# A change to a kernel

A Trainium2 kernel in raw Bass. Each change is traced through the code before it is run; then its result is given, and at the end why.

## The inputs

From the reference program:

~~~python
kernel_name = 'mk_gnn_resnorm_d1_gnn_r8_b42399'
_drawn_inputs = setup_inputs
def setup_inputs(seed: int=0):
    np.random.seed(seed)
    _w = jnp.asarray
    def _rec_inputs():
        import jax
        import jax.numpy as jnp
        _gk = jax.random.key(seed)
        x = -0.000202 + 1 * jax.random.normal(jax.random.fold_in(_gk, 1), (12500, 128), jnp.float32)
        _s = jax.random.randint(jax.random.fold_in(_gk, 2), (200000,), 0, 12500, jnp.int32)
        _d = jax.random.randint(jax.random.fold_in(_gk, 3), (200000,), 0, 12500, jnp.int32)
        _loop = jnp.arange(12500, dtype=jnp.int32)
        src = jnp.concatenate([_s, _d, _loop])
        dst = jnp.concatenate([_d, _s, _loop])
        _o = jnp.argsort(dst, stable=True)
        src = src[_o]
        dst = dst[_o]
        return (x, src, dst)
    x, src, dst = _rec_inputs()
    def _L0_gnn_setup():
        import jax, jax.numpy as jnp
        import numpy as np
        N_NODES = 6250
        N_EDGES = 100000
        IN_FEAT = 128
        OUT_FEAT = 128
        key = jax.random.key(seed)
        ks = jax.random.split(key, 9)
        s = 1.0 / np.sqrt(IN_FEAT)
        return {'x': jax.random.normal(ks[0], (N_NODES, IN_FEAT), dtype=jnp.float32), 'src': jax.random.randint(ks[1], (N_EDGES,), 0, N_NODES), 'dst': jax.random.randint(ks[2], (N_EDGES,), 0, N_NODES), 'W1': jax.random.uniform(ks[3], (IN_FEAT, OUT_FEAT), jnp.float32, -s, s), 'b1': jax.random.uniform(ks[4], (OUT_FEAT,), jnp.float32, -s, s), 'W2': jax.random.uniform(ks[5], (OUT_FEAT, 1), jnp.float32, -s, s), 'b2': jax.random.uniform(ks[6], (1,), jnp.float32, -s, s), 'W4': jax.random.uniform(ks[7], (IN_FEAT, OUT_FEAT), jnp.float32, -s, s), 'b4': jax.random.uniform(ks[8], (OUT_FEAT,), jnp.float32, -s, s)}
    _L0_gnn_all = _L0_gnn_setup()
    _L0_gnn_in = {k: v for k, v in _L0_gnn_all.items() if k in ('W1', 'b1', 'W2', 'b2', 'W4', 'b4')}
    del _L0_gnn_all
    return {'x': x, 'src': src, 'dst': dst, 'L0_gnn_W1': _L0_gnn_in['W1'], 'L0_gnn_b1': _L0_gnn_in['b1'], 'L0_gnn_W2': _L0_gnn_in['W2'], 'L0_gnn_b2': _L0_gnn_in['b2'], 'L0_gnn_W4': _L0_gnn_in['W4'], 'L0_gnn_b4': _L0_gnn_in['b4']}
def setup_inputs(seed=0):
    import zlib
    import numpy as np
    out = dict(_drawn_inputs(seed))
    spreads = {}
    factors = {'L0_gnn_b1': 26.638}
    for name, (base, spread) in spreads.items():
        noise = np.random.default_rng([zlib.crc32(name.encode()), seed]).standard_normal(out[name].shape)
        drawn = base * np.exp(spread * noise) if base else spread * noise
        out[name] = jnp.asarray(drawn.astype(out[name].dtype))
    for name, factor in factors.items():
        out[name] = (out[name] * factor).astype(out[name].dtype)
    return out
~~~

## The kernel

This version passes the check below. Parts that the changes do not touch are left out, as marked.

~~~python
import concourse.bass as bass
from concourse import mybir
from contextlib import ExitStack
FP32 = mybir.dt.float32
BF16 = mybir.dt.bfloat16
I32 = mybir.dt.int32
ALU = mybir.AluOpType
ACT = mybir.ActivationFunctionType
AX = mybir.AxisListType
P = 128
F = 128
EPS = 1e-5
ROUND = 12582912.0
BT = 7
NB = 4
K = BT * NB
CHUNK = K * P
BATCH = BT * P
NEAR = 42
WK = 3 * NEAR
SW = F + 2
RB = 6
SLOTS = 4
DB = 2
HELD = 22
EARLY = 3
PACE = {10: 12, 13: 18, 16: 24}
PAIRS = (BT + 1) // 2
STEPS = 4
GT = 4
COLS = 8
BANKS = 7
STAGES = 4
GU = 4
ZR = 10
class Sizes:
    def __init__(self, nodes, edges):
        self.nodes, self.edges = nodes, edges
        self.chunks = edges // CHUNK
        self.batches = self.chunks * NB
        left = edges - self.chunks * CHUNK
        assert 0 < left <= BATCH
        self.left = left
        self.full_tiles = edges // P
        self.last_rows = edges - self.full_tiles * P
        assert 0 < self.last_rows < P
        self.tiles = self.full_tiles + 1
        self.tail_tiles = self.tiles - self.chunks * K
        self.last_base = nodes - P
        self.gp = max(n for n in range(1, P) if edges % (n * GU) == 0 and nodes % (n * GU) == 0)
        self.edge_turns = edges // (self.gp * GU)
        self.node_tiles = nodes // self.gp
        self.tp = max(n for n in range(1, P + 1) if nodes % (n * GT) == 0)
        self.each = nodes // self.tp
        self.groups = self.each // GT
        self.held = [(h + 1) * self.batches // (HELD + 1) for h in range(HELD)]
        assert min(b - a for a, b in zip([0] + self.held, self.held)) > PAIRS * STEPS and self.groups > 16
class Chain:
    def __init__(self, eng, sem, before):
        self.eng, self.sem, self.count = eng, sem, before
    def __call__(self, ins):
        ins.then_inc(self.sem, 1)
        self.count = self.count + 1
        self.eng.wait_ge(self.sem, self.count)
def wait(eng, sem, value):
    if value > 0:
        eng.wait_ge(sem, value)
def build(nc, x, src, dst, W1, b1, W2, b2, W4, b4, x_cols, x_turned, src_tiles, dst_tiles, firsts, out):
    z = Sizes(x.shape[0], src.shape[0])
    with ExitStack() as ctx:
        def sb(name, shape, dt=FP32):
            return ctx.enter_context(nc.sbuf_tensor(name, shape, dt))
        def ps(name, shape, dt=FP32):
            return ctx.enter_context(nc.psum_tensor(name, shape, dt))
        def sem(name):
            return ctx.enter_context(nc.semaphore(name))
        def sems(name, n):
            return [sem(f"{name}{i}") for i in range(n)]
        acc = nc.dram_tensor("acc", (z.nodes + P, F + 1), FP32, kind="Internal").ap()
        table = nc.dram_tensor("table", (z.nodes, 2 * F), FP32, kind="Internal").ap()
        parts_of = nc.dram_tensor("parts_of", (SLOTS, 3 * P, F), BF16, kind="Internal").ap()
# ... lines 82 to 94 left out
        before = sb("before", [P, P])
# ... lines 96 to 104 left out
        bad = sb("bad", [P, 1])
        arena = sb("arena", [P, RB * BT * 2 * F])
        gath = arena[:, :].rearrange("p (t f) -> p t f", f=2 * F)
        held_x = sb("held_x", [P, HELD * BT, F])
        held_u = sb("held_u", [P, BT, F])
        held_xT = sb("held_xT", [P, 2, P])
# ... lines 111 to 141 left out
        def in_arena(n):
            lo = taken[0]
            taken[0] = lo + n
            assert taken[0] <= RB * BT * 2 * F
            return arena[:, lo:lo + n]
        dst_at = in_arena(z.tiles).bitcast(I32)
        first_i = in_arena(z.batches + 1).bitcast(I32)
# ... lines 149 to 169 left out
        g_rows = in_arena(F + 1)
        g_acc = in_arena(F + 1)
        g_x = in_arena(F)
        g_xT = in_arena(P)
        g_lin = in_arena(F)
        g_mix = in_arena(F)
        ps_z = [ps(f"ps_z{n}", [P, 2 * GT, F]) for n in range(2)]
        ps_sum = ps("ps_sum", [P, 512])
        ps_win = ps("ps_win", [P, 512])
        ps_log = ps("ps_log", [P, 512])
        ps_hid = ps("ps_hid", [P, 512])
        ps_col = ps_win[:, 2 * F:2 * F + P]
        ps_group = [ps_z[0][:, 0:GT, :], ps_z[0][:, GT:2 * GT, :], ps_z[1][:, 0:GT, :], ps_z[1][:, GT:2 * GT, :]] + [
            bank[:, :].rearrange("p (t f) -> p t f", f=F) for bank in (ps_hid, ps_log, ps_sum)]
        ps_rel = [ps_z[n][:, 0:GT, :].rearrange("p t f -> p (t f)") for n in range(2)]
        def ps_wgt(g):
            lo = (g % 2) * BT
            return ps_log[:, lo:lo + tiles_of(g)]
        const_in = sem("const_in")
        w_in = sem("w_in")
        iota_done = sem("iota_done")
        const_chain = sem("const_chain")
        const_done = sem("const_done")
        src_in = sems("src_in", EARLY + 1)
        dst_in = sem("dst_in")
        first_in = sem("first_in")
        base_chain = sem("base_chain")
        base_ready = sem("base_ready")
        rel_ready = sem("rel_ready")
        col_placed = sem("col_placed")
        group_in = sems("group_in", COLS)
        turned = sem("turned")
        turn_copied = sem("turn_copied")
        table_out = sems("table_out", STAGES)
        window_in = sems("window_in", 3)
        win_ready = sem("win_ready")
        own_ready = sem("own_ready")
        win_read = sem("win_read")
        high_ready = sem("high_ready")
        rest_ready = sem("rest_ready")
        mid_ready = sem("mid_ready")
        low_ready = sem("low_ready")
        parts_out = sems("parts_out", 2)
        parts_in = sems("parts_in", 2 * NB)
        rows_of_dst_in = sems("rows_of_dst_in", 2)
        held_in = sem("held_in")
        heldT_ready = sem("heldT_ready")
        heldT_copied = sem("heldT_copied")
        held_u_ready = sem("held_u_ready")
        held_u_copied = sem("held_u_copied")
        x_copied = sem("x_copied")
        gathered = sems("gathered", RB)
        away_ready = sem("away_ready")
        hot_ready = sem("hot_ready")
        z_ready = sem("z_ready")
        z_read = sem("z_read")
        relu_ready = sem("relu_ready")
        logit_ready = sem("logit_ready")
        wgt_ready = sem("wgt_ready")
        wgt_col_ready = sem("wgt_col_ready")
        hot_en_ready = sem("hot_en_ready")
        scaled = sem("scaled")
        summed = sem("summed")
        sums_out = sem("sums_out")
        carry_ready = sem("carry_ready")
        rows_chain = sem("rows_chain")
        rows_done = sem("rows_done")
        norm_chain = sem("norm_chain")
        y_ready = sem("y_ready")
        y_out = sems("y_out", 2)
        judge_chain = sem("judge_chain")
        judged = sem("judged")
        total_ready = sem("total_ready")
        flag_chain = sem("flag_chain")
        flag_ready = sem("flag_ready")
        sp_gate = sem("sp_gate")
        act_gate = sem("act_gate")
        pool_gate = sem("pool_gate")
        dve_gate = sem("dve_gate")
        g_clear = sem("g_clear")
        g_cleared = sem("g_cleared")
        g_tile = sem("g_tile")
        g_ids_in = sems("g_ids_in", GU)
        g_x_in = sems("g_x_in", GU)
        g_added = sems("g_added", GU)
        g_node_in = sems("g_node_in", GU)
        g_node_out = sems("g_node_out", GU)
        (g_theta_ready, g_thetaT_ready, g_thetaT_copied, g_hid_ready, g_relu_ready, g_logit_ready,
         g_wgt_ready, g_terms_ready, g_dst_ready, g_spread, g_same_ready, g_to_ready, g_sum_ready,
         g_rows_ready, g_xT_ready, g_xT_copied, g_lin_ready, g_y_ready, g_chain, gn_chain) = [
            sem(name) for name in (
                "g_theta_ready", "g_thetaT_ready", "g_thetaT_copied", "g_hid_ready", "g_relu_ready",
                "g_logit_ready", "g_wgt_ready", "g_terms_ready", "g_dst_ready", "g_spread",
                "g_same_ready", "g_to_ready", "g_sum_ready", "g_rows_ready", "g_xT_ready",
                "g_xT_copied", "g_lin_ready", "g_y_ready", "g_chain", "gn_chain")]
        last_chunk = z.chunks - 1
        all_batches = z.batches + 1
        first_tiles = RB * BT
        def chunk_of(g):
            return min(g // NB, last_chunk)
        def chunk_and_place(g):
            return chunk_of(g), g - chunk_of(g) * NB
        def end_of(c):
            return all_batches if c == last_chunk else (c + 1) * NB
        def tiles_of(g):
            return z.tail_tiles if g == z.batches else BT
        held_no = {g: h for h, g in enumerate(z.held)}
        ringed = [g for g in range(all_batches) if g not in held_no]
        place = {g: n for n, g in enumerate(ringed)}
        def slot_of(g):
            return (place[g] % RB) * BT
        def landed(g):
            return 16 * (BT * (place[g] // RB) + tiles_of(g))
        def held_step(g):
            for h, at in enumerate(z.held):
                n = g - (z.held[h - 1] + 1 if h else 0)
                if g < at:
                    return (h, n // STEPS, n % STEPS) if 0 <= n < PAIRS * STEPS else None
            return None
        def pair(q):
            return range(2 * q, min(BT, 2 * q + 2))
        def wait_for_table(eng):
            for s in range(STAGES):
                eng.wait_ge(table_out[s], 16 * len(range(s, z.groups, STAGES)))
            eng.wait_ge(x_copied, 16 * z.groups)
        def by_chunk(a, k):
            return a[:, 0:z.chunks * k].rearrange("p (c k) -> p c k", k=k)
        def by_batch(a):
            return a[:, 0:z.chunks * K].rearrange("p (c k) -> p c k", k=BT)
        def spread_over(a, n, k):
            return a[:, 0:n].rearrange("p (c a) -> p c a", a=1).to_broadcast([P, n, k])
        def place_bases(dve):
            v = nc.vector
            link = Chain(dve, base_chain, 0)
            dve.wait_ge(first_in, 16)
            n, c = z.batches, z.chunks
            link(v.tensor_scalar(base_i[:, :], by_chunk(first_i, NB)[:, :, 0], z.last_base, None, ALU.min))
            v.tensor_tensor(by_chunk(near_off, NB), by_chunk(first_i, NB), spread_over(base_i, c, NB), ALU.subtract)
            link(v.tensor_tensor(near_off[:, n:n + 1], first_i[:, n:n + 1], base_i[:, c - 1:c], ALU.subtract))
            link(v.tensor_scalar(near_off[:, :], near_off[:, :], 0.0, float(P - NEAR), ALU.max, ALU.min))
            link(v.tensor_scalar(near_row[:, :], near_off[:, :], 3.0, None, ALU.mult))
            v.tensor_copy(base_f[:, :], base_i[:, :]).then_inc(base_ready, 1)
            dve.wait_ge(base_ready, 1)
            v.tensor_tensor(by_chunk(neg_ids, NB), by_chunk(near_off, NB), spread_over(base_f, c, NB), ALU.add)
            link(v.tensor_tensor(neg_ids[:, n:n + 1], near_off[:, n:n + 1], base_f[:, c - 1:c], ALU.add))
            v.tensor_scalar(neg_ids[:, :], neg_ids[:, :], node_no[:, :], -1.0, ALU.add, ALU.mult).then_inc(base_ready, 1)
            link(v.tensor_tensor(step[:, 1:c], base_f[:, 0:c - 1], base_f[:, 1:c], ALU.subtract))
        def place_rel(dve):
            v = nc.vector
            dve.wait_ge(dst_in, 16)
            lo = z.chunks * K
            v.tensor_tensor(by_chunk(rel, K), by_chunk(dst_at, K), spread_over(base_i, z.chunks, K), ALU.subtract)
            v.tensor_tensor(rel[:, lo:z.tiles], dst_at[:, lo:z.tiles],
                            base_i[:, last_chunk:z.chunks].to_broadcast([P, z.tiles - lo]), ALU.subtract)\
                .then_inc(rel_ready, 1)
            dve.wait_ge(rel_ready, 1)
        def in_table(a, k):
            return a.rearrange("(p i) f -> p i f", i=z.each)[:, k * GT:(k + 1) * GT, :]
        def load_group(sp, k):
            s = k % COLS
            sp.dma_start(group_cols[:, s, :, :], x_turned[:, k * GT:(k + 1) * GT, :]).then_inc(group_in[s], 16)
        def copy_x(sp, k):
            each = z.nodes // z.groups
            sp.dma_start(table[k * each:(k + 1) * each, F:2 * F], x[k * each:(k + 1) * each, :]).then_inc(x_copied, 16)
        def project_group(pe, k):
            s, bank = k % COLS, ps_group[k % BANKS]
            pe.wait_ge(group_in[s], 16 * (k // COLS + 1))
            wait(pe, turn_copied, k - BANKS + 1)
            for t in range(GT):
                last = nc.tensor.matmul(bank[0:z.tp, t, :], group_cols[:, s, t, :], w14[:, 0:F],
                                        start=True, stop=True)
            last.then_inc(turned, 1)
        def copy_group(act, k):
            s = k % STAGES
            act.wait_ge(turned, k + 1)
            wait(act, table_out[s], 16 * (k // STAGES))
            act.sem_inc(act_gate, 1)
            nc.scalar.copy(group_u[0:z.tp, s, :, :], ps_group[k % BANKS][0:z.tp, :, :]).then_inc(turn_copied, 1)
            act.wait_ge(turn_copied, k + 1)
            act.dma_start(in_table(table, k)[:, :, 0:F], group_u[0:z.tp, s, :, :]).then_inc(table_out[s], 16)
        def turn_held(pe, h, q):
            pe.wait_ge(held_in, 16 * BT * HELD)
            wait(pe, held_u_copied, h * PAIRS + q)
            for t, e in enumerate(pair(q)):
                last = nc.tensor.transpose(ps_hid[:, t * P:(t + 1) * P], held_x[:, h * BT + e, :], ident[:, :])
            last.then_inc(heldT_ready, 1)
        def copy_heldT(act, h, q):
            n = len(pair(q))
            act.wait_ge(heldT_ready, h * PAIRS + q + 1)
            wait(act, held_u_ready, h * PAIRS + q)
            nc.scalar.copy(held_xT[:, 0:n, :], ps_hid[:, 0:n * P].rearrange("p (t e) -> p t e", e=P))\
                .then_inc(heldT_copied, 1)
        def project_held(pe, h, q):
            pe.wait_ge(heldT_copied, h * PAIRS + q + 1)
            for t, e in enumerate(pair(q)):
                last = nc.tensor.matmul(ps_hid[:, (2 + t) * P:(3 + t) * P], held_xT[:, t, :], w14[:, 0:F],
                                        start=True, stop=True)
            last.then_inc(held_u_ready, 1)
        def copy_held(act, h, q):
            n = len(pair(q))
            act.wait_ge(held_u_ready, h * PAIRS + q + 1)
            if h:
                act.wait_ge(z_read, z.held[h - 1] + 1)
            nc.scalar.copy(held_u[:, 2 * q:2 * q + n, :],
                           ps_hid[:, 2 * P:(2 + n) * P].rearrange("p (t f) -> p t f", f=F)).then_inc(held_u_copied, 1)
        def load_parts(sp, g):
            buf = g % (2 * NB)
            row = sp.value_load(near_row[0:1, g:g + 1], min_val=0, max_val=3 * (P - NEAR))
            sp.dma_start(parts[0:WK, buf, :], parts_of[chunk_of(g) % SLOTS, bass.ds(row, WK), :])\
                .then_inc(parts_in[buf], 16)
        def store_parts(sp, c):
            sp.wait_ge(low_ready, c + 1)
            sp.sem_inc(sp_gate, 1)
            sp.dma_start(parts_of[c % SLOTS, :, :].rearrange("(p m) f -> p m f", m=3), stage[:, c % 2, :, :])\
                .then_inc(parts_out[c % 2], 16)
            sp.wait_ge(parts_out[c % 2], 16 * (c // 2 + 1))
            sp.sem_inc(sp_gate, 1)
            for g in range(c * NB, end_of(c)):
                load_parts(sp, g)
        def load_window(sp, c):
            base = sp.value_load(base_i[0:1, c:c + 1], min_val=0, max_val=z.last_base)
            sp.dma_start(winT[:, c % 2, :], x_cols[:, bass.ds(base, P)]).then_inc(window_in[c % 3], 16)
            sp.dma_start(window[:, c % 3, :], x[bass.ds(base, P), :]).then_inc(window_in[c % 3], 16)
        def store_result(sp, c):
            sp.wait_ge(y_ready, c + 1)
            if c:
                sp.wait_ge(y_out[(c - 1) % 2], 16 * ((c - 1) // 2 + 1))
            sp.sem_inc(sp_gate, 1)
            base = sp.value_load(base_i[0:1, c:c + 1], min_val=0, max_val=z.last_base)
            sp.dma_start(out[bass.ds(base, P), :], yout[:, c % 2, :]).then_inc(y_out[c % 2], 16)
        def load_src(sp, lo, hi, to):
            sp.dma_start(src_at[:, lo:hi], src_tiles[:, lo:hi]).then_inc(to, 16)
        def windows_sync(sp):
# ... lines 403 to 408 left out
            for k in range(COLS):
                load_group(sp, k)
            for h in range(EARLY + 1):
                lo = z.held[h - 1] * BT + BT if h else 0
                load_src(sp, lo, z.held[h] * BT if h < EARLY else z.tiles, src_in[EARLY])
            for to, what in ((w2[:, :], W2),
                             (b1_rows[:, :], b1.rearrange("(a o) -> a o", a=1).to_broadcast([P, F])),
                             (b4_rows[:, :], b4.rearrange("(a o) -> a o", a=1).to_broadcast([P, F])),
                             (w2_rows[:, :], W2.rearrange("f a -> a f").to_broadcast([P, F])),
                             (b1_col[:, :], b1.rearrange("(p a) -> p a", a=1)),
                             (b2_col[:, :], b2.rearrange("(a o) -> a o", a=1).to_broadcast([P, 1]))):
                sp.dma_start(to, what).then_inc(const_in, 16)
            sp.dma_start(dst_at[:, :], dst_tiles).then_inc(dst_in, 16)
            sp.wait_ge(base_ready, 1)
            sp.sem_inc(sp_gate, 1)
            load_window(sp, 0)
            for k in range(z.groups):
                copy_x(sp, k)
                if k + COLS < z.groups:
                    sp.wait_ge(turned, k + 1)
                    sp.sem_inc(sp_gate, 1)
                    load_group(sp, k + COLS)
            store_parts(sp, 0)
            for c in range(last_chunk + 1):
                if c < last_chunk:
                    wait(sp, rows_done, c - 1)
                    wait(sp, win_ready, c)
                    sp.sem_inc(sp_gate, 1)
                    load_window(sp, c + 1)
                    store_parts(sp, c + 1)
                if c:
                    store_result(sp, c - 1)
            store_result(sp, last_chunk)
            for q in range(2):
                sp.wait_ge(y_out[q], 16 * len(range(q, last_chunk + 1, 2)))
            sp.sem_inc(sp_gate, 1)
        def windows_gpsimd(pool):
            for h, g in enumerate(z.held):
                if h <= EARLY:
                    pool.wait_ge(src_in[h], 16 if h < EARLY else 16 * (EARLY + 1))
                    pool.sem_inc(pool_gate, 1)
                if h in PACE:
                    pool.wait_ge(turned, PACE[h])
                    pool.sem_inc(pool_gate, 1)
                for t in range(BT):
                    ids = bass.IndirectOffsetOnAxis(ap=src_at[:, g * BT + t:g * BT + t + 1], axis=0)
                    nc.gpsimd.indirect_dma_start(held_x[:, h * BT + t, :], None, x, ids).then_inc(held_in, 16)
            wait_for_table(pool)
            pool.wait_ge(judged, 1)
            pool.sem_inc(pool_gate, 1)
            for n, g in enumerate(ringed):
                if n >= RB:
                    pool.wait_ge(scaled, ringed[n - RB] + 1)
                    pool.sem_inc(pool_gate, 1)
                if n >= 3:
                    pool.wait_ge(z_ready, ringed[n - 3] + 1)
                    pool.sem_inc(pool_gate, 1)
                for t in range(tiles_of(g)):
                    ids = bass.IndirectOffsetOnAxis(ap=src_at[:, g * BT + t:g * BT + t + 1], axis=0)
                    nc.gpsimd.indirect_dma_start(gath[:, slot_of(g) + t, :], None, table, ids)\
                        .then_inc(gathered[place[g] % RB], 16)
        def windows_tensor(pe):
            def own_side(g):
                b, buf = g % 2, g % (2 * NB)
                wait(pe, relu_ready, g - 1)
                pe.wait_ge(parts_in[buf], 16 * (g // (2 * NB) + 1))
                pe.wait_ge(hot_ready, g + 1)
                for t in range(tiles_of(g)):
                    last = nc.tensor.matmul(ps_z[b][:, t, :], hot_ne[0:WK, b, t * P:(t + 1) * P],
                                            parts[0:WK, buf, :], start=True, stop=True)
                last.then_inc(z_ready, 1)
            def carry(c):
                pe.wait_ge(carry_ready, c)
                pe.wait_ge(sums_out, c)
                nc.tensor.matmul(ps_sum[:, 0:SW], carry_sel[:, c % 2, :], sums[:, :], start=True, stop=False)
            def add_up(g):
                b = g % 2
                stop = g + 1 == end_of(chunk_of(g))
                pe.wait_ge(hot_en_ready, g + 1)
                pe.wait_ge(scaled, g + 1)
                pe.wait_ge(wgt_col_ready, g + 1)
                for t in range(tiles_of(g)):
                    last = nc.tensor.matmul(ps_sum[:, 0:SW], hot_en[:, b, t, :], scaled_x[:, b, t, :],
                                            start=(g == 0 and t == 0), stop=(stop and t == tiles_of(g) - 1))
                last.then_inc(summed, 1)
            def project_window(c):
                pe.wait_ge(window_in[c % 3], 32 * (c // 3 + 1))
                wait(pe, win_read, c)
                nc.tensor.matmul(ps_win[:, 0:2 * F], winT[:, c % 2, :], w14[:, :], start=True, stop=True)\
                    .then_inc(win_ready, 1)
            pe.wait_ge(w_in, 16 * 2)
            for k in range(z.groups):
                project_group(pe, k)
                if k == z.groups // 2:
                    pe.wait_ge(col_placed, 1)
                    project_window(0)
            pe.wait_ge(turn_copied, z.groups)
            check_tensor(pe)
            own_side(0)
            for g in range(all_batches):
                c, j = chunk_and_place(g)
                if g + 1 < all_batches:
                    own_side(g + 1)
                if j == 0 and c < last_chunk:
                    pe.wait_ge(hot_en_ready, g + 1)
                    project_window(c + 1)
                if j == 0 and c:
                    carry(c)
                add_up(g)
                if held_step(g):
                    h, q, step_no = held_step(g)
                    if step_no == 0:
                        turn_held(pe, h, q)
                    if step_no == 2:
                        project_held(pe, h, q)
        def windows_scalar(act):
            def load_dst_rows(p):
                lo, hi = p * DB * BATCH, min(z.edges, (p + 1) * DB * BATCH)
                nc.scalar.dma_start(dst_rows[0:WK, p % 2, 0:hi - lo],
                                    dst[lo:hi].rearrange("(a e) -> a e", a=1).to_broadcast([WK, hi - lo]))\
                    .then_inc(rows_of_dst_in[p % 2], 16)
            def distance(g):
                b, p, lo = g % 2, g // DB, g % DB * BATCH
                n = tiles_of(g) * P if g < z.batches else z.left
                wait(act, hot_ready, g - 1)
                act.wait_ge(rows_of_dst_in[p % 2], 16 * (p // 2 + 1))
                nc.scalar.activation(away[0:WK, b, 0:n], dst_rows[0:WK, p % 2, lo:lo + n], ACT.Abs,
                                     bias=neg_ids[0:WK, g:g + 1]).then_inc(away_ready, 1)
            def one_hot(g):
                b = g % 2
                n = tiles_of(g) * P if g < z.batches else z.left
                wait(act, z_ready, g - 1)
                act.wait_ge(away_ready, g + 1)
                nc.scalar.activation(hot_ne[0:WK, b, 0:n], away[0:WK, b, 0:n], ACT.Relu, bias=ones_col[0:WK, :],
                                     scale=-1.0).then_inc(hot_ready, 1)
            def gate(g):
                b, n = g % 2, tiles_of(g)
                wait(act, summed, g - 1)
                act.wait_ge(logit_ready, g + 1)
                nc.scalar.activation(ps_wgt(g), logit[:, b, 0:n], ACT.Sigmoid, bias=b2_col[:, :])\
                    .then_inc(wgt_ready, 1)
                nc.scalar.activation(scaled_x[:, b, 0:n, F], logit[:, b, 0:n], ACT.Sigmoid, bias=b2_col[:, :])\
                    .then_inc(wgt_col_ready, 1)
            def high(c):
                act.wait_ge(own_ready, c + 1)
                wait(act, parts_out[c % 2], 16 * (c // 2))
                nc.scalar.copy(stage[:, c % 2, 0, :], own[:, :]).then_inc(high_ready, 1)
            def mid(c):
                act.wait_ge(rest_ready, c + 1)
                nc.scalar.copy(stage[:, c % 2, 1, :], rest[:, :]).then_inc(mid_ready, 1)
# ... lines 559 to 565 left out
                    mid(0)
            act.wait_ge(const_in, 16 * 6)
            act.wait_ge(base_ready, 2)
            for g in range(2):
                distance(g)
                one_hot(g)
            load_dst_rows(2)
            for g in range(all_batches):
                c, j = chunk_and_place(g)
                if j == 2 and c < last_chunk:
                    mid(c + 1)
                gate(g)
                if j == 1 and c < last_chunk:
                    high(c + 1)
                if g + 2 < all_batches:
                    distance(g + 2)
                    one_hot(g + 2)
                if g % DB == DB - 1 and (g + 3) // DB * DB + DB < all_batches:
                    load_dst_rows((g + 3) // DB + 1)
                if held_step(g):
                    h, q, step_no = held_step(g)
                    if step_no == 1:
                        copy_heldT(act, h, q)
                    if step_no == 3:
                        copy_held(act, h, q)
        def inverse_root(link):
            v = nc.vector
            link(v.tensor_scalar(var[:, :], mv[:, 1:2], EPS, None, ALU.add))
            v.tensor_scalar(neg_half[:, :], var[:, :], -0.5, None, ALU.mult)
            link(v.tensor_scalar(bits[:, :], var[:, :].bitcast(I32), 1, None, ALU.logical_shift_right))
            link(v.tensor_scalar(rstd[:, :].bitcast(I32), bits[:, :], -1.0, float(0x5F3759DF), ALU.mult, ALU.add))
            for _ in range(3):
                link(v.scalar_tensor_tensor(square[:, :], rstd[:, :], rstd[:, :], neg_half[:, :],
                                            ALU.mult, ALU.mult))
                link(v.scalar_tensor_tensor(rstd[:, :], square[:, :], 1.5, rstd[:, :], ALU.add, ALU.mult))
        ROWS, NORM = 4, 9
        def windows_vector(dve):
            v = nc.vector
            def difference(g):
                b, n = g % 2, tiles_of(g)
                dve.wait_ge(z_ready, g + 1)
                if g in held_no:
                    dve.wait_ge(held_u_copied, (held_no[g] + 1) * PAIRS)
                    u = held_u[:, 0:n, :]
                else:
                    dve.wait_ge(gathered[place[g] % RB], landed(g))
                    u = gath[:, slot_of(g):slot_of(g) + n, 0:F]
                v.tensor_tensor(ps_z[b][:, 0:n, :], ps_z[b][:, 0:n, :], u, ALU.subtract).then_inc(z_read, 1)
                dve.wait_ge(z_read, g + 1)
            def weigh(g):
                b, n = g % 2, tiles_of(g)
                wait(dve, logit_ready, g)
                v.scalar_tensor_tensor(diff[:, 0:n, :], ps_z[b][:, 0:n, :], 0.0,
                                       w2_rows[:, :].rearrange("p (a f) -> p a f", a=1).to_broadcast([P, n, F]),
                                       ALU.max, ALU.mult).then_inc(relu_ready, 1)
            def add_logit(g):
                b, n = g % 2, tiles_of(g)
                wait(dve, wgt_col_ready, g - 1)
                dve.wait_ge(relu_ready, g + 1)
                v.tensor_reduce(logit[:, b, 0:n], diff[:, 0:n, :], AX.X, ALU.add).then_inc(logit_ready, 1)
            def one_hot_rows(g):
                b, n, lo = g % 2, tiles_of(g), g * BT
                wait(dve, summed, g - 1)
                v.tensor_tensor(hot_en[:, b, 0:n, :],
                                ps_col.rearrange("p (a n) -> p a n", a=1).to_broadcast([P, n, P]),
                                rel[:, lo:lo + n].rearrange("p (t a) -> p t a", a=1).to_broadcast([P, n, P]),
                                ALU.is_equal).then_inc(hot_en_ready, 1)
            def scale_rows(g):
                b, n = g % 2, tiles_of(g)
                rows = held_x[:, held_no[g] * BT:held_no[g] * BT + n, :] if g in held_no else \
                    gath[:, slot_of(g):slot_of(g) + n, F:2 * F]
                dve.wait_ge(wgt_ready, g + 1)
                v.tensor_tensor(scaled_x[:, b, 0:n, 0:F], rows,
                                ps_wgt(g).rearrange("p (t a) -> p t a", a=1).to_broadcast([P, n, F]), ALU.mult)\
                    .then_inc(scaled, 1)
            def take_sums(c):
                dve.wait_ge(summed, end_of(c))
                v.tensor_copy(sums[:, :], ps_sum[:, 0:SW]).then_inc(sums_out, 1)
            def take_window(c):
                dve.wait_ge(win_ready, c + 1)
                wait(dve, low_ready, c)
                v.tensor_tensor(own[:, :], ps_win[:, 0:F], b1_rows[:, :], ALU.add).then_inc(own_ready, 1)
                wait(dve, rows_done, c - 2)
                v.tensor_tensor(lin[:, c % 3, :], ps_win[:, F:2 * F], b4_rows[:, :], ALU.add).then_inc(win_read, 1)
            def take_high(c):
                dve.wait_ge(high_ready, c + 1)
                v.tensor_tensor(rest[:, :], own[:, :], stage[:, c % 2, 0, :], ALU.subtract).then_inc(rest_ready, 1)
            def low(c):
                dve.wait_ge(mid_ready, c + 1)
                v.tensor_tensor(stage[:, c % 2, 2, :], rest[:, :], stage[:, c % 2, 1, :], ALU.subtract)\
                    .then_inc(low_ready, 1)
            def select_carry(c):
                v.tensor_scalar(carry_sel[:, c % 2, :], col_minus_row[:, :], step[:, c:c + 1], None,
                                ALU.is_equal).then_inc(carry_ready, 1)
            def finish_rows(c):
                link = Chain(dve, rows_chain, c * ROWS)
                dve.wait_ge(sums_out, c + 1)
                dve.wait_ge(win_read, c + 1)
                link(v.tensor_scalar(sw1[:, :], sums[:, F:F + 1], 1.0, None, ALU.add))
                link(v.scalar_tensor_tensor(mix[:, :], window[:, c % 3, :], sw1[:, :],
                                            sums[:, 0:F], ALU.mult, ALU.subtract))
# ... lines 667 to 669 left out
                link(v.bn_stats(stats[:, :], y[:, :]))
                dve.sem_inc(dve_gate, 1)
                link(v.bn_aggr(mv[:, :], stats[:, :]))
            def normalise(c):
                link = Chain(dve, norm_chain, c * NORM)
                inverse_root(link)
                dve.sem_inc(dve_gate, 1)
                wait(dve, y_out[c % 2], 16 * (c // 2))
                v.scalar_tensor_tensor(yout[:, c % 2, :], y[:, :], mv[:, 0:1], rstd[:, :].to_broadcast([P, F]),
                                       ALU.subtract, ALU.mult).then_inc(y_ready, 1)
            def judge(piece):
# ... lines 681 to 699 left out
                if piece == 3:
                    for w, (e, most) in enumerate(((0, P - 1.0), (2, P - 1.0), (3, NEAR - 1.0), (5, NEAR - 1.0), (6, 0.0))):
                        v.tensor_scalar(wrong[:, w:w + 1], extremes[:, e:e + 1], most, None, ALU.is_gt)
                    for w, (e, least) in enumerate(((1, 0.0), (2, 0.0), (4, 0.0), (5, 0.0), (7, -float(P)))):
                        v.tensor_scalar(wrong[:, 5 + w:6 + w], extremes[:, e:e + 1], least, None, ALU.is_lt)
                    v.tensor_scalar(wrong[:, 10:11], base_f[:, 0:1], 0.0, None, ALU.not_equal)
                    link(v.tensor_scalar(wrong[:, 11:12], base_f[:, last_chunk:z.chunks], float(z.last_base), None,
                                         ALU.not_equal))
                    v.tensor_reduce(bad[:, :], wrong[:, :], AX.X, ALU.add).then_inc(judged, 1)
# ... lines 709 to 742 left out
        JUDGE = (0, 2, 3, 4)
        def constants_gpsimd(pool):
            nc.gpsimd.iota(col_minus_row[:, :], [[1, P]], base=0, channel_multiplier=-1,
                           allow_small_or_imprecise_dtypes=True).then_inc(iota_done, 1)
            nc.gpsimd.iota(row_no[:, :], [[0, 1]], base=0, channel_multiplier=1,
                           allow_small_or_imprecise_dtypes=True).then_inc(iota_done, 1)
        def constants_vector(dve):
            v = nc.vector
            dve.wait_ge(iota_done, 2)
            link = Chain(dve, const_chain, 0)
            v.tensor_scalar(ident[:, :], col_minus_row[:, :], 0.0, None, ALU.is_equal)
            v.tensor_scalar(before[:, :], col_minus_row[:, :], 0.0, None, ALU.is_lt)
            v.tensor_scalar(ps_col, col_minus_row[:, :], row_no[:, :], None, ALU.add).then_inc(col_placed, 1)
            link(v.tensor_scalar(part_no[:, :], row_no[:, :], 1.0, 1.0 / 3.0, ALU.subtract, ALU.mult))
            link(v.tensor_scalar(node_no[:, :], part_no[:, :], ROUND, None, ALU.add))
            link(v.tensor_scalar(node_no[:, :], node_no[:, :], ROUND, None, ALU.subtract))
            v.memset(ones_col[:, :], 1.0)
            v.memset(scaled_x[:, :, :, F + 1:SW], 1.0)
            v.memset(hot_ne[:, :, :], 0.0)
            v.tensor_scalar(spare_row[:, :], row_no[:, :], float(z.nodes), None, ALU.add).then_inc(const_done, 1)
            dve.wait_ge(const_done, 1)
        def check_tensor(pe):
            pe.wait_ge(judged, 1)
            nc.tensor.matmul(ps_log[0:1, 0:1], bad[:, :], ones_col[:, :], start=True, stop=True)\
                .then_inc(total_ready, 1)
        def check_vector(dve):
            link = Chain(dve, flag_chain, 0)
            dve.wait_ge(total_ready, 1)
            link(nc.vector.tensor_scalar(flag_f[0:1, :], ps_log[0:1, 0:1], 1.0, None, ALU.min))
            nc.vector.tensor_copy(flag[0:1, :], flag_f[0:1, :]).then_inc(flag_ready, 1)
        G, tiles = z.gp, z.edge_turns * GU
        def edge_tiles(eng, tile):
            with eng.Fori(0, z.edge_turns) as i:
                for u in range(GU):
                    tile(i * GU + u, i, u)
        def node_tiles(eng, tile):
            with eng.Fori(0, z.node_tiles // GU) as i:
                for u in range(GU):
                    tile(i * GU + u, i, u)
        def general_sync(sp):
# ... lines 783 to 790 left out
            sp.wait_ge(g_cleared, 16 * (per // ZR + 1))
            sp.sem_inc(g_tile, 1)
            def edge(t, i, u):
                sp.wait_ge(g_tile, t + 1)
                sp.dma_start(g_src[0:G, :], src[bass.ds(t * G, G)].rearrange("(p a) -> p a", a=1))\
                    .then_inc(g_ids_in[u], 16)
                sp.dma_start(g_dst[0:G, :], dst[bass.ds(t * G, G)].rearrange("(p a) -> p a", a=1))\
                    .then_inc(g_ids_in[u], 16)
            def node(n, i, u):
                sp.dma_start(g_acc[0:G, :], acc[bass.ds(n * G, G), :]).then_inc(g_node_in[u], 16)
                sp.dma_start(g_x[0:G, :], x[bass.ds(n * G, G), :]).then_inc(g_node_in[u], 16)
                sp.wait_ge(g_y_ready, n + 1)
                sp.dma_start(out[bass.ds(n * G, G), :], yout[0:G, 0, :]).then_inc(g_node_out[u], 16)
                sp.wait_ge(g_node_out[u], 16 * (i + 1))
                sp.sem_inc(sp_gate, 1)
            edge_tiles(sp, edge)
            sp.wait_ge(g_tile, tiles + 1)
            node_tiles(sp, node)
        def general_gpsimd(pool):
            def edge(t, i, u):
                pool.wait_ge(g_ids_in[u], 32 * (i + 1))
                pool.sem_inc(pool_gate, 1)
                for to, ids in ((g_xs, g_src), (g_xd, g_dst)):
                    nc.gpsimd.indirect_dma_start(to[0:G, :], None, x,
                                                 bass.IndirectOffsetOnAxis(ap=ids[0:G, :], axis=0))\
                        .then_inc(g_x_in[u], 16)
                pool.wait_ge(g_rows_ready, t + 1)
                pool.sem_inc(pool_gate, 1)
                nc.gpsimd.indirect_dma_start(acc, bass.IndirectOffsetOnAxis(ap=g_to[0:G, :], axis=0),
                                             g_rows[0:G, :], None, compute_op=ALU.add)\
                    .then_inc(g_added[u], 16)
                pool.wait_ge(g_added[u], 16 * (i + 1))
                pool.sem_inc(g_tile, 1)
            edge_tiles(pool, edge)
        def general_tensor(pe):
            def edge(t, i, u):
# ... lines 827 to 842 left out
            def node(n, i, u):
                pe.wait_ge(g_node_in[u], 32 * (i + 1))
                nc.tensor.transpose(ps_rel[1][:, 0:G], g_x[0:G, :], ident[0:G, 0:G]).then_inc(g_xT_ready, 1)
                pe.wait_ge(g_xT_copied, n + 1)
                nc.tensor.matmul(ps_win[0:G, 0:F], g_xT[:, 0:G], w14[:, F:2 * F], start=True, stop=True)\
                    .then_inc(g_lin_ready, 1)
# ... lines 849 to 851 left out
            def edge(t, i, u):
                act.wait_ge(g_thetaT_ready, t + 1)
                nc.scalar.copy(g_thetaT[:, 0:G], ps_rel[1][:, 0:G]).then_inc(g_thetaT_copied, 1)
                act.wait_ge(g_hid_ready, t + 1)
                nc.scalar.activation(g_hidden[:, 0:G], ps_hid[:, 0:G], ACT.Relu, bias=b1_col[:, :])\
                    .then_inc(g_relu_ready, 1)
                act.wait_ge(g_logit_ready, t + 1)
                nc.scalar.activation(g_wgt[0:G, :], ps_log[0:G, 0:1], ACT.Sigmoid, bias=b2_col[0:G, :])\
                    .then_inc(g_wgt_ready, 1)
            def node(n, i, u):
                act.wait_ge(g_xT_ready, n + 1)
                nc.scalar.copy(g_xT[:, 0:G], ps_rel[1][:, 0:G]).then_inc(g_xT_copied, 1)
            edge_tiles(act, edge)
            node_tiles(act, node)
        def general_vector(dve):
            EDGE, NODE = 4, 14
# ... lines 868 to 871 left out
            def edge(t, i, u):
# ... lines 873 to 878 left out
                dve.wait_ge(g_spread, t + 1)
                v.tensor_scalar(g_same[0:G, 0:G], ps_rel[0][0:G, 0:G], g_dst_f[0:G, :], None, ALU.is_equal)\
                    .then_inc(g_same_ready, 1)
                dve.wait_ge(g_same_ready, t + 1)
# ... lines 883 to 889 left out
                dve.wait_ge(g_wgt_ready, t + 1)
                v.tensor_scalar(g_terms[0:G, 0:F], g_theta[0:G, :], g_wgt[0:G, :], None, ALU.mult)\
                    .then_inc(g_terms_ready, 1)
                dve.wait_ge(g_to_ready, t + 1)
                dve.wait_ge(g_sum_ready, t + 1)
                v.tensor_copy(g_rows[0:G, :], ps_sum[0:G, 0:F + 1]).then_inc(g_rows_ready, 1)
            def node(n, i, u):
# ... lines 897 to 903 left out
                link(v.bn_stats(stats[0:G, :], y[0:G, :]))
                dve.sem_inc(dve_gate, 1)
                link(v.bn_aggr(mv[0:G, :], stats[0:G, :]))
                inverse_root(link)
# ... lines 908 to 910 left out
            node_tiles(dve, node)
        def unless_placed(eng, general):
            eng.wait_ge(flag_ready, 1)
            asked = eng.value_load(flag[0:1, :], min_val=0, max_val=1)
            with eng.If(asked > 0):
                general(eng)
        block = ctx.enter_context(nc.Block())
        @block.sync
        def _(sp):
            windows_sync(sp)
            unless_placed(sp, general_sync)
        @block.gpsimd
        def _(pool):
            constants_gpsimd(pool)
            windows_gpsimd(pool)
            unless_placed(pool, general_gpsimd)
        @block.tensor
        def _(pe):
            pe.wait_ge(const_done, 1)
            windows_tensor(pe)
            unless_placed(pe, general_tensor)
        @block.scalar
        def _(act):
            act.wait_ge(const_done, 1)
            windows_scalar(act)
            unless_placed(act, general_scalar)
        @block.vector
        def _(dve):
            constants_vector(dve)
            windows_vector(dve)
            unless_placed(dve, general_vector)
_INS = ["x", "src", "dst", "L0_gnn_W1", "L0_gnn_b1", "L0_gnn_W2", "L0_gnn_b2", "L0_gnn_W4", "L0_gnn_b4"]
def lay_out(inputs):
# ... lines 944 to 953 left out
    arrays["in_firsts"] = _np.ascontiguousarray(dst[0::BATCH])
    return arrays
def kernel(**inputs):
    import concourse.bacc as _bacc
    from concourse import mybir as _mybir
    from concourse.bass_utils import run_bass_kernel_spmd as _run
    nc = _bacc.Bacc("TRN2", target_bir_lowering=False, num_devices=1)
    arrays = lay_out(inputs)
    args = [nc.dram_tensor(name, a.shape, _mybir.dt.from_np(a.dtype), kind="ExternalInput").ap()
            for name, a in arrays.items()]
    out = nc.dram_tensor("out", arrays["in_x"].shape, _mybir.dt.float32, kind="ExternalOutput").ap()
    build(nc, *args, out)
    r = _run(nc, [arrays], core_ids=[0])
    return r.results[0]["out"]
~~~

## The check

Each version is built for the chip and then run in the instruction-level simulator with its race detector on. The run must end, and the outputs must be finite and agree with the reference within bounds. A version can fail by a data race, a semaphore race, a deadlock, NaN or inf, wrong values, a read of memory that it has not written, or a refusal by the build. The simulator fills memory that was never written with NaN and refuses most reads of bytes that still belong to an earlier tile.

## Change 1, to the kernel above

~~~diff
--- before.py
+++ after.py
@@ -19,6 +19,7 @@
 NEAR = 42
 WK = 3 * NEAR
 SW = F + 2
+AHEAD = 3
 RB = 6
 SLOTS = 4
 DB = 2
@@ -280,6 +281,9 @@
             return (place[g] % RB) * BT
         def landed(g):
             return 16 * (BT * (place[g] // RB) + tiles_of(g))
+        ring_gathers = [(g, t) for g in ringed for t in range(tiles_of(g))]
+        def landed_so_far(g, t):
+            return 16 * (BT * (place[g] // RB) + t + 1)
         def held_step(g):
             for h, at in enumerate(z.held):
                 n = g - (z.held[h - 1] + 1 if h else 0)
@@ -451,6 +455,9 @@
                     pool.wait_ge(turned, PACE[h])
                     pool.sem_inc(pool_gate, 1)
                 for t in range(BT):
+                    if h * BT + t >= AHEAD:
+                        pool.wait_ge(held_in, 16 * (h * BT + t - AHEAD + 1))
+                        pool.sem_inc(pool_gate, 1)
                     ids = bass.IndirectOffsetOnAxis(ap=src_at[:, g * BT + t:g * BT + t + 1], axis=0)
                     nc.gpsimd.indirect_dma_start(held_x[:, h * BT + t, :], None, x, ids).then_inc(held_in, 16)
             wait_for_table(pool)
@@ -460,10 +467,11 @@
                 if n >= RB:
                     pool.wait_ge(scaled, ringed[n - RB] + 1)
                     pool.sem_inc(pool_gate, 1)
-                if n >= 3:
-                    pool.wait_ge(z_ready, ringed[n - 3] + 1)
-                    pool.sem_inc(pool_gate, 1)
                 for t in range(tiles_of(g)):
+                    if n * BT + t >= AHEAD:
+                        g_in, t_in = ring_gathers[n * BT + t - AHEAD]
+                        pool.wait_ge(gathered[place[g_in] % RB], landed_so_far(g_in, t_in))
+                        pool.sem_inc(pool_gate, 1)
                     ids = bass.IndirectOffsetOnAxis(ap=src_at[:, g * BT + t:g * BT + t + 1], axis=0)
                     nc.gpsimd.indirect_dma_start(gath[:, slot_of(g) + t, :], None, table, ids)\
                         .then_inc(gathered[place[g] % RB], 16)
~~~

### Trace

1. The diff, hunk by hunk.
 - Hunk 1: the constant `AHEAD = 3`.
 - Hunk 2: the list `ring_gathers` of (g, t) and the count `landed_so_far(g, t)`, in units of the `gathered` semaphores.
 - Hunk 3: in the held loop of `windows_gpsimd`, a wait on `held_in` and a `pool_gate` increment before each gather into `held_x` from number 3 on.
 - Hunk 4: in the ring loop, the wait on `z_ready` for batch n - 3 goes; a wait on one of the six `gathered` semaphores, with a `pool_gate` increment, comes before each gather into `gath` from number 3 on.

2. Sizes. Edges are 200000 + 200000 + 12500 = 412500 and nodes 12500. `CHUNK` is 3584, so chunks = 115, batches = 460, left = 340, full_tiles = 3222, tiles = 3223 and tail_tiles = 3223 - 3220 = 3. `held` is 20, 40, ..., 440, which gives 22 batches. `ringed` has 461 - 22 = 439 entries, the last of them g = 460 at place 438. `ring_gathers` has 438 * 7 + 3 = 3069 entries.

3. Index of the ring list: can `ring_gathers[n * BT + t - AHEAD]` miss its entry or go out of range? The only short batch is the last. At n = 0, t = 3 the index is 0, (0, 0). At n = 1, t = 0 it is 4, (0, 4). At n = 100, t = 0 it is 697, place 99, t 4. At n = 438, t = 2 it is 3065, place 437, t 6, inside 3069 entries. The index always names the gather issued three earlier, so the arithmetic is right.

4. Counts and a possible deadlock: do the new waits ask for more than has been issued? Place 437 uses `gathered[5]`, and `landed_so_far` gives 16 * (7 * 72 + 7) = 8176; 73 visits of seven gathers give 16 * 511 = 8176. In the held loop the last gather is number 153 and waits for 16 * 151 = 2416 out of 153 * 16 = 2448 already issued. Every threshold is covered by increments of DMAs issued earlier on the same instruction stream, and those DMAs need nothing later from that stream. No cycle arises from the new waits.

5. The removed wait: did `pool.wait_ge(z_ready, ringed[n - 3] + 1)` protect memory? The slot is n % 6, and the surviving line `pool.wait_ge(scaled, ringed[n - RB] + 1)` orders reuse. `scale_rows(n - 6)` reads columns F:2F of the slot. `difference(n - 6)` reads columns 0:F earlier on the same engine, and the DVE waits on `z_read` before going on. The `scaled` count therefore also covers the u read.
 Did it protect the part of `arena` shared by the general path? `wait_for_table` and `judged` remain before the ring, and `z_ready` for a batch at least three back gives no order there at n < 3. Removing it leaves `scaled` to close slot reuse, at distance six.

6. Held loop, first trips. Each gather is `nc.gpsimd.indirect_dma_start(held_x[:, h * BT + t, :], None, x, ids).then_inc(held_in, 16)`. Gathers 0, 1 and 2 go out with no wait on `held_in`. Before gather 3 the new line is `wait_ge(held_in, 16)`. Three DMAs are then in flight on the one semaphore, able to bring it to 48 between them. Which increments make 16?

7. By the Trainium skill's DMA page, a DMA raises its semaphore in sixteen +1 steps posted by engines that finish independently, and two DMAs in flight on one semaphore let a wait for the first one's count pass on the second one's early increments. So `held_in >= 16` can be met by gather 0 alone, by gather 1 or 2, or by a mix such as 6 + 5 + 5. Nothing printed orders these increments: the gathers come from one queue, but the same page says that completion is not ordered by issue on a queue.

8. Middle and last trips of the held loop. Before gather 70 the wait is `16 * 68 = 1088`; gathers 0 to 69 are issued, with room up to 1120. The count 1088 can again be met by different subsets of the last increments, and earlier gathers are never waited for in full. Before gather 153 the wait is 2416 with 2448 issued. The shape is the same on 151 trips. The former wait, `pe.wait_ge(held_in, 16 * BT * HELD)`, asks for 2464, the total, and no subset meets that.

9. Does a consumer depend on the partial count? The new wait guards only issue pace; no read of `held_x` follows it on the Pool, and `turn_held` still waits for 2464. Batches on DVE reading `held_x` in `scale_rows` come after `held_u_copied`, which follows that total. The data stays ordered. The fault in question is therefore not a data race but a wait whose meeting increments are ambiguous.

10. Ring loop. At n = 0, t = 3 the wait is `gathered[0] >= 16` with gathers t = 0, 1, 2 of place 0 all on `gathered[0]`. The ambiguity is the same: 16 out of a possible 48. At n = 1, t = 0 it is `gathered[0] >= 80` with 112 issued. At n = 1, t = 2 it is `gathered[0] >= 112`, the full count, which is unambiguous. So most of the seven waits per batch are partial ones, while `landed(g)` on the DVE waits for 112 per visit with the next visit of the slot held back by `scaled`.

11. Contrast with the other DMA waits. `group_in` has eight semaphores, `table_out` four, and `parts_in` eight, with one DMA in flight on each; `window_in` waits for both DMAs, 32; `const_in` waits for all six; `src_in[EARLY]` waits for 16 * (EARLY + 1). In each printed case the threshold is the sum of everything in flight. `held_in` and `gathered` now break that pattern. The lines of `windows_sync` that fill `src_in[0..2]` are left out, and the change does not touch them.

12. Legality. `wait_ge` and `sem_inc(pool_gate, 1)` on the Pool repeat forms already in that function; no new operand, buffer or bank appears. No build refusal follows from the hunks.

13. Weighing. Indices, totals, slot reuse and data order close. What stays open is the throttle: from gather 3 of the held loop on, a wait for 16 * (i - 2) on a semaphore shared by DMAs in flight, which different increments can meet. It is in the program on every schedule and is met before any ring batch. With the race detector on, the forecast is a semaphore race at `held_in`, repeated at `gathered`. The remaining doubt is whether the detector treats gathers of one Pool queue as ordered; the Trainium skill gives no such order.

Verdict before the run: it fails with a semaphore race (chance of passing: 13 in 100).

### Result

The version failed with a semaphore race.

~~~text
SemaphoreRace: Pool (I-12299) waits for semaphore $151 held_in >= 16, which can be met by Pool (I-12291) (incremented it to 16) and also by Pool (I-12297) (incremented it to 48): on hardware the wait may pass after either.
~~~

## Trying a fix

Step 7 found it: the wait `held_in >= 16` before gather 3 can be met by gather 0 (I-12291, count 16) or by the increments up to I-12297 (count 48), likely gather 2. Step 10 names the same slip on `gathered`; both need one semaphore per gather in flight.

~~~diff
--- before.py
+++ after.py
@@ -214,5 +214,5 @@
         parts_in = sems("parts_in", 2 * NB)
         rows_of_dst_in = sems("rows_of_dst_in", 2)
-        held_in = sem("held_in")
+        held_in = sems("held_in", AHEAD)
         heldT_ready = sem("heldT_ready")
         heldT_copied = sem("heldT_copied")
@@ -280,9 +280,7 @@
         def slot_of(g):
             return (place[g] % RB) * BT
-        def landed(g):
-            return 16 * (BT * (place[g] // RB) + tiles_of(g))
-        ring_gathers = [(g, t) for g in ringed for t in range(tiles_of(g))]
-        def landed_so_far(g, t):
-            return 16 * (BT * (place[g] // RB) + t + 1)
+        assert AHEAD <= RB
+        def landed(g, s):
+            return 16 * len(range(s, place[g] * BT + tiles_of(g), RB))
         def held_step(g):
             for h, at in enumerate(z.held):
@@ -353,5 +351,6 @@
             act.dma_start(in_table(table, k)[:, :, 0:F], group_u[0:z.tp, s, :, :]).then_inc(table_out[s], 16)
         def turn_held(pe, h, q):
-            pe.wait_ge(held_in, 16 * BT * HELD)
+            for s in range(AHEAD):
+                pe.wait_ge(held_in[s], 16 * len(range(s, BT * HELD, AHEAD)))
             wait(pe, held_u_copied, h * PAIRS + q)
             for t, e in enumerate(pair(q)):
@@ -456,9 +455,11 @@
                     pool.sem_inc(pool_gate, 1)
                 for t in range(BT):
-                    if h * BT + t >= AHEAD:
-                        pool.wait_ge(held_in, 16 * (h * BT + t - AHEAD + 1))
+                    m = h * BT + t
+                    if m >= AHEAD:
+                        pool.wait_ge(held_in[m % AHEAD], 16 * (m // AHEAD))
                         pool.sem_inc(pool_gate, 1)
                     ids = bass.IndirectOffsetOnAxis(ap=src_at[:, g * BT + t:g * BT + t + 1], axis=0)
-                    nc.gpsimd.indirect_dma_start(held_x[:, h * BT + t, :], None, x, ids).then_inc(held_in, 16)
+                    nc.gpsimd.indirect_dma_start(held_x[:, h * BT + t, :], None, x, ids)\
+                        .then_inc(held_in[m % AHEAD], 16)
             wait_for_table(pool)
             pool.wait_ge(judged, 1)
@@ -469,11 +470,11 @@
                     pool.sem_inc(pool_gate, 1)
                 for t in range(tiles_of(g)):
-                    if n * BT + t >= AHEAD:
-                        g_in, t_in = ring_gathers[n * BT + t - AHEAD]
-                        pool.wait_ge(gathered[place[g_in] % RB], landed_so_far(g_in, t_in))
+                    m = n * BT + t
+                    if m >= AHEAD:
+                        pool.wait_ge(gathered[(m - AHEAD) % RB], 16 * ((m - AHEAD) // RB + 1))
                         pool.sem_inc(pool_gate, 1)
                     ids = bass.IndirectOffsetOnAxis(ap=src_at[:, g * BT + t:g * BT + t + 1], axis=0)
                     nc.gpsimd.indirect_dma_start(gath[:, slot_of(g) + t, :], None, table, ids)\
-                        .then_inc(gathered[place[g] % RB], 16)
+                        .then_inc(gathered[m % RB], 16)
         def windows_tensor(pe):
             def own_side(g):
@@ -617,5 +618,6 @@
                     u = held_u[:, 0:n, :]
                 else:
-                    dve.wait_ge(gathered[place[g] % RB], landed(g))
+                    for s in range(RB):
+                        dve.wait_ge(gathered[s], landed(g, s))
                     u = gath[:, slot_of(g):slot_of(g) + n, 0:F]
                 v.tensor_tensor(ps_z[b][:, 0:n, :], ps_z[b][:, 0:n, :], u, ALU.subtract).then_inc(z_read, 1)
~~~

At most one gather is in flight per semaphore, and its successor there is issued only after its full count has been waited for. Held totals are 832, 816 and 816; the largest ring total is 8192, below the former 8224. The DVE waits for every gather of a batch over six semaphores. Two more semaphores, a left-out use of a changed name, or a race behind the removed `z_ready` wait remain the risks. Chance of passing: 85 in 100.

The patched version passed the check.

The run shows that with one semaphore per gather in flight the check finds no ambiguous wait; the patched version was not run on a chip. The patch cures the fault and keeps `AHEAD = 3`. The DVE now waits for the gathers of its batch and for all ring gathers before it; formerly it waited only for those on the one semaphore of its slot. The split of `gathered` was not tested apart from that of `held_in`. Removing the `z_ready` wait showed no second fault.

## Why change 1 failed

The rule that decides the case is on the Trainium skill's DMA page: nothing orders DMAs across the engines over which each is spread, even when they come from one queue, so a wait meant for one DMA can pass on the early increments of another that shares its semaphore. In the passing kernel, `held_in` was waited on only for its total, 16 * 154 = 2464, in `turn_held`, which no subset of the gathers can reach.

On a chip the early wait would only loosen the pacing. The Pool reads nothing of `held_x` after it, and `turn_held` still asked for 2464. So by the code the checker alone objects (not run).

The trace in hindsight. The forecast of a semaphore race at `held_in` was right. Steps 6 and 7 decided it: the mix of increments in step 7, such as 6 + 5 + 5, holds. Step 7's "Nothing printed orders these increments" is too wide. By the same DMA page an increment lands only after every earlier write of its own engine, and all 16 engines post one for each Pool DMA, so gather 1 or 2 cannot bring its full 16 before gather 0 has; only across the engines is there no order. For the same reason step 8's "earlier gathers are never waited for in full" is too wide: at 1088 of 1120 at most 32 increments are missing, so an engine is at most 32 gathers behind and gathers 0 to 37 are complete. The counts 2416 of 2448 in step 8 and 8176 in step 4 recompute. Step 9's distinction between pace and data stands. The result settles step 13's doubt: the checker does not take the increments of gathers of one Pool queue as ordered. Step 10's second fault, on `gathered`, was not reported; the patched version mends it too, with `gathered[m % RB]` and full counts. The order of `difference` before `scale_rows` on the DVE, used in steps 5 and 9, rests partly on left-out lines of `windows_vector`. Step 11 leaves the fills of `src_in[0..2]` open.

To carry over. When a change adds a wait to limit the DMAs in flight, compare its threshold with all increments that can have reached that semaphore by then. An increment that the wait does not count is safe if it is ordered after the wait, or after the increments that the wait counts. If it is ordered after neither, as with a later DMA already in flight, it can help to meet the wait. Then give each DMA in flight its own semaphore, or wait for the total, even where the wait only paces issue.
